# A change to a kernel

A Trainium2 kernel in raw Bass. Each change is traced through the code before it is run; then its result is given, and at the end why.

## The inputs

The reference program's inputs, by name, type and shape:

~~~text
L0_attn_x: float32 [8, 1024, 256]
L0_attn_w_qkva: float32 [768, 256]
L0_attn_gamma: float32 [256]
L0_ffn_router_w: float32 [256, 8]
L0_ffn_w0_kernel: float32 [8, 256, 1368]
L0_ffn_w1_kernel: float32 [8, 256, 1368]
L0_ffn_wo_kernel: float32 [8, 1368, 256]
~~~

## The kernel

This version passes the check below. Parts that the changes do not touch are left out, as marked.

~~~python
from contextlib import ExitStack
import numpy as np
import concourse.bass as bass
from concourse import mybir
F32 = mybir.dt.float32
F32R = mybir.dt.float32r
BF16 = mybir.dt.bfloat16
I32 = mybir.dt.int32
ALU = mybir.AluOpType
ACT = mybir.ActivationFunctionType
AXX = mybir.AxisListType.X
P = 128
PREPARE = (5, 7)
LN_EPS = 1e-5
NORM_MIN = 1e-12
SCATTER_SPLIT = 2
FREE_MUL = 2
FREE_DOWN = 3
FREE_ROWS = 2
class Turn:
    def __init__(self, value):
        self.value = value
    def plus(self, n):
        return Turn(self.value + n)
    @property
    def parity(self):
        return self.value % 2
def wait(eng, sem, turn, per, more):
    if turn.value * per + more > 0:
        eng.wait_ge(sem, turn.value * per + more)
class Chain:
    def __init__(self, eng, sem, per):
        self.eng, self.sem, self.per = eng, sem, per
    def begin(self, turn, done=0):
        self.turn, self.n = turn, done
# ... lines 36 to 39 left out
    def end(self):
        assert self.n == self.per, (self.n, self.per)
def lines(ap):
    return ap.rearrange("p (i q c) -> p q i c", q=4, c=4)
def build(nc, x_in, w_qkva, gamma_in, router_in, w0_in, w1_in, wo_in, out):
    G, S, D = x_in.shape
    E, _, H = w0_in.shape
    CAP = (2 * S // E + 3) // 4 * 4
    KD = D // P
    TILES = S // P
    HT = TILES // 2
    T = HT * P
    NCH = 3 * D // P
    HC = -(-H // P)
    HLAST = H - (HC - 1) * P
    REC = 8
    GT1, GT2, EX1, TOK, SRC = range(5)
    ESLOTS = G * CAP
    NSLOT = E * ESLOTS
    FT = ESLOTS // T
    FJ = T // P
    NTOK = G * S
    UCOL = 2 * KD * P
    WCOL = UCOL + D
# ... lines 64 to 68 left out
    assert (G, KD, TILES, FT, T, FJ) == (8, 2, 8, 4, 512, 4) and E * 16 <= P
# ... lines 70 to 72 left out
    with ExitStack() as ctx:
        def sb(name, shape, dt=F32):
            return ctx.enter_context(nc.sbuf_tensor(name, shape, dt))
        def sem(name):
            return ctx.enter_context(nc.semaphore(name))
        xring = sb("xring", [P, XSLOTS * XG])
        rows2 = sb("rows2", [P, 2, FJ, D])
# ... lines 80 to 82 left out
        def ahead(name):
            sb(name + "_lead", [P, P - AHEAD - 4])
            tile = sb(name, [P, 2 * KD * T + 8], F32R)[:, 4:4 + 2 * KD * T]
# ... lines 86 to 91 left out
        sig = sb("sig", [P, KD, T])
        y = sb("y", [P, 2, KD, T])
        z = sb("z", [P, 2, KD, T])
        x2nT = sb("x2nT", [P, KD, T])
        whi = sb("whi", [P, HC, UCOL], F32R)
        wlo = sb("wlo", [P, HC, UCOL], F32R)
        wo = sb("wo", [P, HC, 2, D], F32R)
        stage = sb("stage", [P, STAGES, WCOL])
        hhi = sb("hhi", [P, 3, T], F32R)
        hlo = sb("hlo", [P, 3, T], F32R)
        ident = sb("ident", [P, P])
        before = sb("before", [P, P], BF16)
        ones = sb("ones", [P, P], BF16)
        router = sb("router", [P, KD, E])
        gamma = sb("gamma", [P, KD])
        halves = sb("halves", [P, 2, HT])
        rank = sb("rank", [P, E])
# ... lines 109 to 112 left out
        mv1 = sb("mv1", [P, 2, HT, 2])
        ve1 = sb("ve1", [P, 2, HT])
        sc1 = sb("sc1", [P, 2, 2, HT])
        nb1 = sb("nb1", [P, 2, 2, HT])
# ... lines 117 to 122 left out
        dl = sb("dl", [P, TILES, E])
        ex = sb("ex", [P, TILES, E])
        sm = sb("sm", [P, TILES])
        rs = sb("rs", [P, TILES])
        raw = sb("raw", [P, TILES, E])
        eq = sb("eq", [P, TILES, E])
        gate = sb("gate", [P, 2, TILES])
        top = sb("top", [P, 2, TILES])
        mask = sb("mask", [P, 2, TILES + 1, E], BF16)
        cnt1 = sb("cnt1", [P, E])
        pos = sb("pos", [P, 2, TILES, E])
# ... lines 134 to 136 left out
        part = sb("part", [P, FJ, D])
        gsel = sb("gsel", [P, 2, FJ])
        gslot = sb("gslot", [P, 2, FJ])
        records = sb("records", [P, 2, TILES, REC])
        slot_records = sb("slot_records", [P, FT, FJ, REC])
        fill = sb("fill", [P, 2, FJ, REC])
        zero = sb("zero", [P, D // P])
        wraw = rows[:, 0].rearrange("p j c -> p (j c)")[:, 0:NCH * D].rearrange("p (c d) -> p c d", c=NCH)
        ysb = xring[:, 0:2 * FJ * D].rearrange("p (b j c) -> p b j c", b=2, j=FJ)
        gel = sig
        hf = y[:, 0]
# ... lines 148 to 150 left out
        tC = bank[5:7]
        lg = bank[7][:, 0:TILES * E]
        cum = bank[7][:, 128:128 + 2 * (TILES + 1) * E].rearrange("p (k t e) -> p k t e", k=2, e=E)
        tot = cum[:, 0, TILES, :]
        tr = bank[0]
# ... lines 156 to 161 stand in the diff
            return bank[3]
        def y_half(e, t, j):
            if in_drain(e, t):
                return yb[j // 2][:, (j % 2) * D:(j % 2 + 1) * D]
            return yb[j][:, 0:D]
        def bank_user(e, t, hc):
            c = HC * t + hc
            return c - 1 if in_drain(e, t) or (e, t, hc) == (0, 2, 0) else c - 2
# ... lines 170 to 181 left out
        stats_chain1 = sem("stats_chain1")
# ... lines 183 to 186 left out
        stats1 = sem("stats1")
        pow1 = sem("pow1")
        fac1 = sem("fac1")
# ... lines 190 to 230 left out
        mul_done = sem("mul_done")
        h_hi = sem("h_hi")
        h_lo = sem("h_lo")
        down = sem("down")
        y_read = sem("y_read")
# ... lines 236 to 241 stand in the diff
            return xring[:, bass.ds(at, n * D)]
        def pipeline(stage_fn):
            for i in range(-2, G):
                stage_fn(Turn(i))
        before_last, last_group = Turn(G - 2), Turn(G - 1)
        SCATTERED = 16 * 2 * HT
        def wait_scattered(eng, g, h):
            if g.value >= 2:
                eng.wait_ge(scattered[h][g.parity], SCATTERED * (g.value // 2))
        def live(i, ahead):
            return 0 <= i.value + ahead < G
        def experts(eng, fn):
            for e in range(E):
                fn(e, e == E - 1)
        def weight_loads(sync, e, hc):
            n = P if hc < HC - 1 else HLAST
            c = slice(hc * P, hc * P + n)
            s = hc % STAGES
            for k, w in enumerate((w0_in, w1_in)):
# ... lines 261 to 267 left out
        assert HC == 11
# ... lines 269 to 274 left out
        def _(sync):
            def ring_half(g, h):
                at = (g.value % XSLOTS) * XG + h * HT * D
                return xring[:, bass.ds(at, HT * D)].rearrange("p (j c) -> p j c", j=HT)
            def load_x(g, h):
                if g.value >= XSLOTS:
                    wait(sync, x1_stored[h], g, 16, -16 * (XSLOTS - 1))
                    wait(sync, norm2, g, 2, -2 * XSLOTS + h + 1)
                wait(sync, x_loaded[h], g, 16, 0)
                sync.dma_start(
                    ring_half(g, h),
                    x_in[bass.ds(g.value, 1), h * T:(h + 1) * T, :].rearrange("o (j p) c -> p (o j) c", p=P),
                ).then_inc(x_loaded[h], 16)
            def store_x1(g, h):
                wait(sync, x1_done, g, 2, h + 1)
                wait(sync, x1_stored[h], g, 16, 0)
                sync.dma_start(
                    out[bass.ds(g.value, 1), h * T:(h + 1) * T, :].rearrange("o (j p) c -> p (o j) c", p=P),
# ... lines 293 to 298 left out
            def store_x2(g, h):
                wait(sync, norm2, g, 2, h + 1)
                wait(sync, x2_stored[h], g, 16, 0)
                at = g.parity * S + h * T
                sync.dma_start(x2_rows[g.value // 2][at:at + T, :].rearrange("(j p) c -> p j c", p=P),
                               rows[:, g.parity, h * HT:(h + 1) * HT, :]).then_inc(x2_stored[h], 16)
            def empty_slots():
                tile_slots = slots[0:NSLOT, :].rearrange("(e t p j) c -> t p e (j c)", e=E, t=FT, j=FJ)
                for t in range(FT):
                    src = fill[:, t // 2, :, :].rearrange("p j c -> p (j c)")
                    sync.dma_start(tile_slots[t], src.unsqueeze(1).to_broadcast([P, E, FJ * REC])).then_inc(emptied, 16)
# ... lines 310 to 319 stand in the diff
            for hc in range(STAGES):
                weight_loads(sync, 0, hc)
            load_x(Turn(2), 0)
            load_x(Turn(2), 1)
            sync.wait_ge(fill_made, 1)
            empty_slots()
            def step(i):
                for h in range(2):
                    store_x1(i.plus(-1), h)
                    store_x2(i.plus(-1), h)
                    if i.value + 2 < G:
                        load_x(i.plus(2), h)
            def load_records(e, t):
# ... lines 333 to 336 left out
                else:
                    sync.wait_ge(rows_free, FT * (e - 1) + t + 1 + FREE_ROWS)
                src = slots[0:NSLOT, :].rearrange("(e s) c -> e s c", e=E)[bass.ds(e, 1), t * T:(t + 1) * T, :]
# ... lines 340 to 342 left out
            step(Turn(1))
            first_weights(5, 7)
            step(Turn(2))
            first_weights(7, 9)
            step(Turn(3))
            first_weights(9, 11)
            step(Turn(4))
            load_records(0, 0)
            step(Turn(5))
            step(Turn(6))
            load_records(0, 1)
            step(Turn(G - 1))
            step(Turn(G))
# ... lines 356 to 358 left out
            def expert(e, last):
                for t in range(FT):
                    if e > 0 and t == 0:
                        load_records(e, FT - 1)
                    elif t > 0 and not last:
# ... lines 364 to 370 left out
        def _(pool):
            pool.sem_inc(rows_free, FREE_ROWS)
# ... lines 373 to 379 left out
            pool.memset(halves[:, :, :], -0.5)
# ... lines 381 to 385 left out
            pool.iota(fill[:, :, :, SRC].bitcast(I32), pattern=[[0, 2], [0, FJ]], base=2 * S, channel_multiplier=0)
            pool.iota(records[:, :, :, SRC].bitcast(I32), pattern=[[S, 2], [P, TILES]], base=0, channel_multiplier=1)
            pool.iota(fill[:, 0, :, TOK].bitcast(I32), pattern=[[1, FJ]], base=NTOK - T, channel_multiplier=FJ)
            pool.iota(fill[:, 1, :, TOK].bitcast(I32), pattern=[[1, FJ]], base=0,
                      channel_multiplier=FJ).then_inc(fill_made, 1)
            pool.iota(rank[:, :], pattern=[[-1, E]], base=E, channel_multiplier=0,
                      allow_small_or_imprecise_dtypes=True)
            pool.iota(dump[:, :, :].rearrange("p g t -> p (g t)"), pattern=[[P, 4 * TILES]], base=NSLOT, channel_multiplier=1,
                      allow_small_or_imprecise_dtypes=True)
            pool.iota(tokid[:, :], pattern=[[P, TILES]], base=0, channel_multiplier=1,
                      allow_small_or_imprecise_dtypes=True)
# ... lines 397 to 403 stand in the diff
                wait(pool, stats2, g, 2, h + 1)
                pool.tensor_tensor(sc2[:, h, :], ve2[:, h, :], halves[:, 0, :], ALU.pow).then_inc(pow2, 1)
            def scatter(g, a, b):
                if a == 0:
                    pool.wait_ge(emptied, 16 * 2 * FT)
# ... lines 409 to 414 left out
            def gather(e, t):
# ... lines 416 to 422 left out
                for j in range(FJ):
# ... lines 424 to 426 left out
            def step(i):
                A, C, Dg, late = (live(i, n) for n in (1, -1, -2, -3))
                if i.value == -2:
                    pool.wait_ge(consts_made, 1)
                if late:
                    scatter(i.plus(-3), SCATTER_SPLIT, SCATTER_SPLIT + 1)
                if A:
                    powers1(i.plus(1))
                if i.value == G - 1:
                    gather(0, 0)
                if C:
                    powers2(i.plus(-1), 0)
                if late:
                    scatter(i.plus(-3), SCATTER_SPLIT + 1, TILES - 1)
                if C:
                    powers2(i.plus(-1), 1)
                if late:
                    scatter(i.plus(-3), TILES - 1, TILES)
                if Dg:
                    scatter(i.plus(-2), 0, SCATTER_SPLIT)
            pipeline(step)
            gather(0, 1)
            scatter(Turn(G - 3), SCATTER_SPLIT, TILES)
            powers2(last_group, 0)
            powers2(last_group, 1)
            for h in range(2):
                pool.wait_ge(x1_stored[h], 16 * G)
            def expert(e, last):
                for t in range(FT):
                    if t + 2 < FT:
                        gather(e, t + 2)
                    elif not last:
# ... lines 459 to 461 left out
                    for j in range(FJ):
                        pool.wait_ge(y_read, FT * FJ * e + FJ * t + j + 1 + FJ)
# ... lines 464 to 466 left out
                    pool.wait_ge(added, 16 * FJ * FT * e + 16 * FJ * (t + 1))
                    pool.sem_inc(rows_free, 1)
# ... lines 469 to 472 left out
        def _(act):
            act.sem_inc(y_read, FJ)
            act.wait_ge(consts_made, 1)
            act.activation(nb2[:, 0, 0:1], halves[:, 0, 0:1], ACT.Sigmoid)
            def sigmoid(g, h, ch):
# ... lines 478 to 484 stand in the diff
                                          bias=nb1[:, g.parity, h, j:j + 1], scale=sc1[:, g.parity, h, j:j + 1])
                last.then_inc(norm1, 1)
            def split1(g, h):
                if g.value == 0:
                    act.wait_ge(consts_loaded, 32)
                wait(act, t1, g, 2, h + 1)
                for k in range(KD):
                    act.activation(xThi[:, h, k, :], tA[k][:, :], ACT.Copy, scale=gamma[:, k:k + 1]).then_inc(split_hi, 1)
# ... lines 493 to 500 left out
            def read_t2(g, h):
                wait(act, t2, g, 2, h + 1)
                wait(act, logits, g, 2, h)
                for k in range(KD):
                    act.activation(x2nT[:, k, :], tC[k][:, :], ACT.Copy).then_inc(x2nT_done, 1)
# ... lines 506 to 508 left out
            def projection_weights():
                act.wait_ge(wq_t, 1)
                for k in range(KD):
                    for a, b in ((0, 512), (512, NCH * P)):
                        act.activation(wThi[:, k, a:b], bank[2 + 2 * k + a // 512][:, 0:b - a],
                                       ACT.Copy).then_inc(wq_hi, 1)
            def first_weights(hc):
                staged(act, 0, hc)
                act.activation(whi[:, hc, :], stage[:, hc % STAGES, 0:UCOL], ACT.Copy)
                act.activation(wo[:, hc, 0, :], stage[:, hc % STAGES, UCOL:WCOL], ACT.Copy).then_inc(w_hi0, 1)
            def prepare(e, t, k):
                act.wait_ge(ft, KD * FT * e + KD * t + k + 1)
                act.activation(xThi[:, t % 2, k, :], tr[:, :], ACT.Copy).then_inc(fx_hi, 1)
            def step(i):
                A, B, C, Dg = live(i, 1), live(i, 0), live(i, -1), live(i, -2)
                first = first_chunks.get(i.value, ())
                if i.value == -1:
                    normalise1(Turn(0), 0)
                    projection_weights()
                    split1(Turn(0), 0)
                    normalise1(Turn(0), 1)
# ... lines 530 to 534 left out
                if Dg:
                    exponent(i.plus(-2))
                if B:
                    sigmoid(i, 0, 1)
                if C:
                    normalise2(i.plus(-1), 0)
                if A:
                    normalise1(i.plus(1), 0)
                if B:
                    sigmoid(i, 1, 0)
                if A:
                    split1(i.plus(1), 0)
                if i.value == G - 1:
                    wait(act, q_done, i, 4, 2)
                    prepare(0, 0, 0)
                if C:
                    read_t2(i.plus(-1), 0)
# ... lines 552 to 563 stand in the diff
            act.wait_ge(scan_done, 4 * G)
            def drain(t, hc):
                if (t, hc) == (0, 1):
                    exponent(before_last)
                if (t, hc) == (0, 7):
# ... lines 569 to 577 left out
            def next_weights(e, hc):
                staged(act, e + 1, hc)
                act.wait_ge(down, HC * FT * e + HC * (FT - 1) + hc + 1 + FREE_DOWN)
                act.activation(whi[:, hc, :], stage[:, hc % STAGES, 0:UCOL], ACT.Copy)
                act.activation(wo[:, hc, 0, :], stage[:, hc % STAGES, UCOL:WCOL], ACT.Copy).then_inc(w_hi, 1)
            def expert(e, last):
                for t in range(FT):
                    fetch = t == FT - 1 and not last
                    for hc in range(HC):
                        n = P if hc < HC - 1 else HLAST
                        c = HC * t + hc
                        act.wait_ge(up0, HC * FT * e + c + 1)
                        act.activation(gel[0:n, hc % 2, :], up_gate(e, t, hc)[0:n, :],
# ... lines 591 to 598 stand in the diff
                            drain(t, hc)
                        if fetch and hc >= 3:
                            next_weights(e, hc - 3)
                        if e > 0 and t == 0 and hc < 3:
                            next_weights(e - 1, HC - 3 + hc)
                    act.wait_ge(gate_done, FT * e + t + 1)
                    act.wait_ge(y_read, FJ * (FT * e + t + 1))
                    if (e, t) == (0, 0):
# ... lines 607 to 619 stand in the diff
                        else:
                            act.activation(part[:, j, :], yb[j][:, D:2 * D], ACT.Copy,
                                           scale=gslot[:, t % 2, j:j + 1]).then_inc(part_done, 1)
            experts(act, expert)
        @block.vector
        def _(dve):
            dve.sem_inc(w_split, HC)
            dve.sem_inc(mul_done, FREE_MUL)
            in_stats1 = Chain(dve, stats_chain1, 4)
            in_stats2 = Chain(dve, stats_chain2, 4)
            in_gate = Chain(dve, gate_chain, FT + 1)
            MIN_VAR = LN_EPS * NORM_MIN ** 2 / D
            def statistics1(g, h, a=0, b=HT):
# ... lines 633 to 635 left out
                if b == HT:
                    last.then_inc(stats_chain1, 1)
            def spread1(g, h):
                wait(dve, stats_chain1, g, 4, 2 * h + 1)
                for j in range(HT):
                    last = dve.bn_aggr(mv1[:, h, j, :], st1[:, h, j, :])
                last.then_inc(stats_chain1, 1)
            def variance1(g):
# ... lines 644 to 651 stand in the diff
                dve.scalar_tensor_tensor(out=xTlo[:, h, k, :], in0=tA[k][:, :], scalar=gamma[:, k:k + 1],
                                         in1=xThi[:, h, k, :].bitcast(F32), op0=ALU.mult,
                                         op1=ALU.subtract).then_inc(split_lo, 1)
            def scan(g, h, ch):
                n = 2 * h + ch + 1
                wait(dve, sig_done, g, 4, n)
                wait(dve, kv_done, g, 4, n)
                dve.tensor_tensor_scan(y[:, h, ch, :], sig[:, ch, :], pkv[:, :],
                                       0.0 if h == 0 else y[:, 0, ch, T - 1:T], ALU.mult, ALU.add).then_inc(scan_done, 1)
            def outputs(g, h, ch):
                n = 2 * h + ch + 1
                wait(dve, scan_done, g, 4, n)
                wait(dve, q_done, g, 4, n)
                wait(dve, back, g, 2, h - 1)
                dve.tensor_tensor(z[:, h, ch, :], pq[:, :], y[:, h, ch, :], ALU.mult).then_inc(z_done, 1)
# ... lines 667 to 686 left out
            def factors2(g, h):
                wait(dve, pow2, g, 2, h + 1)
                dve.scalar_tensor_tensor(out=nb2[:, h, :], in0=mv2[:, h, :, 0], scalar=-1.0, in1=sc2[:, h, :],
                                         op0=ALU.mult, op1=ALU.mult).then_inc(fac2, 1)
            def over_experts(ap):
                return ap.unsqueeze(2).to_broadcast([P, TILES, E])
            def flat(ap):
                return ap.rearrange("p t e -> p (t e)")
            lg3 = lg.rearrange("p (t e) -> p t e", e=E)
            ranks = rank[:, :].unsqueeze(1).to_broadcast([P, TILES, E])
# ... lines 697 to 700 left out
            def choice(g, n):
# ... lines 702 to 704 left out
                elif n == 2:
# ... lines 706 to 710 left out
                elif n == 1:
                    dve.tensor_tensor(dl[:, :, :], lg3, over_experts(mx[:, :]), ALU.subtract).then_inc(shifted, 1)
                elif n == 2:
                    dve.reduce_sum(sm[:, :], ex[:, :, :], AXX).then_inc(choose_chain, 1)
                elif n == 3:
                    dve.reciprocal(rs[:, :], sm[:, :]).then_inc(choose_chain, 1)
                elif n == 4:
                    dve.tensor_tensor(raw[:, :, :], ex[:, :, :], over_experts(rs[:, :]), ALU.mult).then_inc(choose_chain, 1)
                elif n in (5, 11):
                    dve.reduce_max(gate[:, k, :], p[:, :, :], AXX).then_inc(choose_chain, 1)
                elif n in (6, 12):
                    dve.tensor_tensor(eq[:, :, :], p[:, :, :], over_experts(gate[:, k, :]),
                                      ALU.is_equal).then_inc(choose_chain, 1)
                elif n in (7, 13):
                    dve.tensor_tensor(dl[:, :, :], eq[:, :, :], ranks, ALU.mult).then_inc(choose_chain, 1)
                elif n in (8, 14):
                    dve.reduce_max(top[:, k, :], dl[:, :, :], AXX).then_inc(choose_chain, 1)
                elif n == 9:
                    dve.tensor_tensor(first_mask, dl[:, :, :], over_experts(top[:, 0, :]),
                                      ALU.is_equal).then_inc(choose_chain, 1)
                elif n == 10:
                    dve.scalar_tensor_tensor(out=flat(ex[:, :, :]), in0=flat(first_mask), scalar=0.0,
                                             in1=flat(raw[:, :, :]), op0=ALU.is_equal,
                                             op1=ALU.mult).then_inc(choose_chain, 1)
# ... lines 735 to 740 left out
            def placing(g, n):
# ... lines 742 to 746 left out
                elif n == 1:
                    dve.tensor_tensor(pos[:, 0, :, :], cum[:, 0, 0:TILES, :], first_mask, ALU.mult)
                elif n == 2:
                    wait(dve, place_chain, g, 7, 1)
                    dve.tensor_tensor(pos[:, 1, :, :], cum[:, 1, 0:TILES, :],
                                      cnt1[:, :].unsqueeze(1).to_broadcast([P, TILES, E]),
                                      ALU.add).then_inc(cum_read, 1)
                elif n == 3:
                    wait(dve, cum_read, g, 1, 1)
                    dve.tensor_tensor(pos[:, 1, :, :], pos[:, 1, :, :], second_mask, ALU.mult).then_inc(place_chain, 1)
                elif n == 4:
# ... lines 758 to 760 left out
                elif n == 5:
# ... lines 762 to 764 left out
                    dve.scalar_tensor_tensor(out=row_gates, in0=psel[:, :, :], scalar=float(CAP), in1=gate[:, :, :],
                                             op0=ALU.is_lt, op1=ALU.mult).then_inc(place_chain, 1)
                elif n == 6:
                    dve.scalar_tensor_tensor(out=slotf[:, :, :], in0=top[:, :, :], scalar=-float(ESLOTS),
                                             in1=psel[:, :, :], op0=ALU.mult, op1=ALU.add).then_inc(place_chain, 1)
                elif n == 7:
                    wait(dve, place_chain, g, 7, 5)
                    dve.scalar_tensor_tensor(out=slotf[:, :, :].rearrange("p k t -> p (k t)"),
                                             in0=slotf[:, :, :].rearrange("p k t -> p (k t)"),
                                             scalar=float(E * ESLOTS + g.value * CAP), in1=dump[:, g.parity],
                                             op0=ALU.add, op1=ALU.subtract).then_inc(place_chain, 1)
                elif n == 8:
                    wait(dve, place_chain, g, 7, 6)
                    dve.scalar_tensor_tensor(out=slotf[:, :, :], in0=row_gates, scalar=0.0, in1=slotf[:, :, :],
                                             op0=ALU.not_equal, op1=ALU.mult).then_inc(place_chain, 1)
                elif n == 9:
# ... lines 781 to 783 left out
                elif n == 10:
                    dve.tensor_scalar(row[:, :, EX1], top[:, 0, :], -1.0, float(E), ALU.mult, ALU.add)
                else:
                    dve.tensor_scalar(row[:, :, TOK].bitcast(I32), tokid[:, :], float(g.value * S), None,
                                      ALU.add).then_inc(routed, 1)
            def projection_weights():
                for k in range(KD):
                    for m, (a, b) in enumerate(((0, 512), (512, NCH * P))):
# ... lines 792 to 794 left out
            def gates(e, t):
                dve.wait_ge(records_loaded[t], 16 * (e + 1))
                record = slot_records[:, t]
                dve.scalar_tensor_tensor(out=gsel[:, 0, :], in0=record[:, :, EX1], scalar=expert_no[:, :],
                                         in1=record[:, :, GT1], op0=ALU.is_equal, op1=ALU.mult)
                in_gate.begin(Turn(e), t)
                in_gate.link(dve.scalar_tensor_tensor(out=gsel[:, 1, :], in0=record[:, :, EX1],
                                                      scalar=expert_no[:, :], in1=record[:, :, GT2],
                                                      op0=ALU.not_equal, op1=ALU.mult))
                dve.tensor_tensor(gslot[:, t % 2, :], gsel[:, 0, :], gsel[:, 1, :], ALU.add).then_inc(gate_done, 1)
            def prepare(e, t, k):
                p = t % 2
                dve.wait_ge(fx_hi, KD * FT * e + KD * t + k + 1)
                dve.tensor_tensor(xTlo[:, p, k, :], tr[:, :], xThi[:, p, k, :].bitcast(F32),
                                  ALU.subtract).then_inc(fx_lo, 1)
            def first_weights(hc):
                dve.wait_ge(w_hi0, hc + 1)
                dve.tensor_tensor(wlo[:, hc, :], stage[:, hc % STAGES, 0:UCOL], whi[:, hc, :].bitcast(F32),
                                   ALU.subtract)
                dve.tensor_tensor(wo[:, hc, 1, :], stage[:, hc % STAGES, UCOL:WCOL], wo[:, hc, 0, :].bitcast(F32),
                                   ALU.subtract).then_inc(w_split0, 1)
# ... lines 816 to 826 stand in the diff
                statistics1(Turn(1), 0)
                spread1(Turn(1), 0)
            def step(i):
                S, A, B, C, Dg = (live(i, n) for n in (2, 1, 0, -1, -2))
                first, ahead, back1, back2 = i.plus(2), i.plus(1), i.plus(-1), i.plus(-2)
                if C:
                    residual(back1, 0, 0)
                    residual(back1, 0, 1)
                if A:
                    statistics1(ahead, 1)
                    spread1(ahead, 1)
                    variance1(ahead)
                if C:
                    for j in range(HT):
                        statistics2(back1, 0, j)
                    spread2(back1, 0)
                    variance2(back1, 0)
# ... lines 844 to 854 stand in the diff
                if Dg:
                    choose(back2, 3, 4)
                split1(i, 1, 1)
                if Dg:
                    choose(back2, 4, 5)
                scan(i, 0, 1)
                if Dg:
                    choose(back2, 5, 6)
                outputs(i, 0, 1)
                if Dg:
                    choose(back2, 6, 7)
                if C:
                    residual(back1, 1, 0)
                if Dg:
                    choose(back2, 7, 8)
                if C:
                    residual(back1, 1, 1)
                if Dg:
                    choose(back2, 8, 9)
                for j in range(HT):
                    if C:
                        statistics2(back1, 1, j)
                    if Dg:
                        choose(back2, 9 + j, 10 + j)
                if C:
                    spread2(back1, 1)
                if Dg:
                    choose(back2, 13, 14)
                if C:
                    variance2(back1, 1)
# ... lines 885 to 895 stand in the diff
                    split1(ahead, 0, 0)
                if Dg:
                    place(back2, 5, 7)
                if A:
                    split1(ahead, 0, 1)
                if i.value == G - 1:
                    gates(0, 0)
                    prepare(0, 0, 0)
# ... lines 904 to 907 left out
                if Dg:
                    place(back2, 8, 9)
                if S:
                    statistics1(first, 0, 2, HT)
                if Dg:
# ... lines 913 to 921 stand in the diff
            first_steps()
            for i in range(G):
                step(Turn(i))
            def drain(t, hc):
                if (t, hc) == (0, 0):
# ... lines 927 to 946 left out
                if (t, hc) == (0, 6):
                    factors2(last_group, 0)
# ... lines 949 to 956 left out
                if (t, hc) == (0, 8):
                    choose(before_last, 14, 16)
                    factors2(last_group, 1)
# ... lines 960 to 975 left out
            def rows_out(e, t):
                dve.wait_ge(rows_free, FT * e + t + 1)
                for j in range(FJ):
                    dve.wait_ge(part_done, FJ * (FT * e + t - 2) + j + 1)
                    dve.scalar_tensor_tensor(out=ysb[:, t % 2, j, :], in0=y_half(e, t, j),
                                             scalar=gslot[:, t % 2, j:j + 1], in1=part[:, j, :],
                                             op0=ALU.mult, op1=ALU.add).then_inc(y_read, 1)
            def next_weights(e, hc):
                dve.wait_ge(w_hi, HC * e + hc + 1)
                dve.tensor_tensor(wlo[:, hc, :], stage[:, hc % STAGES, 0:UCOL], whi[:, hc, :].bitcast(F32),
                                  ALU.subtract)
                dve.tensor_tensor(wo[:, hc, 1, :], stage[:, hc % STAGES, UCOL:WCOL], wo[:, hc, 0, :].bitcast(F32),
                                  ALU.subtract).then_inc(w_split, 1)
            def expert(e, last):
                for t in range(FT):
                    fetch = t == FT - 1 and not last
                    for hc in range(HC):
                        n = P if hc < HC - 1 else HLAST
                        c = HC * t + hc
                        dve.wait_ge(gelu_done, HC * FT * e + c + 1)
                        dve.wait_ge(up1, HC * FT * e + c + 1)
# ... lines 997 to 1003 stand in the diff
                        if hc == PREPARE[0] and t < FT - 1:
                            gates(e, t + 1)
                        elif hc == PREPARE[0] and not last:
                            in_gate.begin(Turn(e), FT)
                            in_gate.link(dve.tensor_scalar(expert_no[:, :], expert_no[:, :], 1.0, None, ALU.add))
                            gates(e + 1, 0)
                        if hc in PREPARE and (t < FT - 1 or not last):
                            prepare(*(e, t + 1) if t < FT - 1 else (e + 1, 0), PREPARE.index(hc))
                        if fetch and hc >= 3:
# ... lines 1013 to 1019 stand in the diff
        def _(pe):
            pe.sem_inc(down, FREE_DOWN)
            pe.wait_ge(consts_made, 1)
            PARTS = ((0, 0), (0, 1), (1, 0))
            def third(g, h, ch, part):
                n = 2 * h + ch
                if (g.value, n, part) == (0, 0, "a"):
# ... lines 1027 to 1031 left out
                elif part == "kv":
# ... lines 1033 to 1037 left out
            def project(dst, which, h, ch):
                cols = slice((which * KD + ch) * P, (which * KD + ch + 1) * P)
                for m, (wp, xp) in enumerate(PARTS):
                    for k in range(KD):
                        last = pe.matmul(lines(dst[:, :]), (wThi, wTlo)[wp][:, k, cols],
                                         lines((xThi, xTlo)[xp][:, h, k, :]),
# ... lines 1044 to 1063 left out
            def transpose2(g, h):
                wait(pe, norm2, g, 2, h + 1)
                if h == 0:
                    wait(pe, x1_done, g, 2, 2)
                else:
                    wait(pe, x2nT_done, g, 4, 2)
                for j in range(HT):
                    for k in range(KD):
                        last = pe.transpose(tC[k][:, j * P:(j + 1) * P], rows[:, g.parity, h * HT + j, k * P:(k + 1) * P], ident[:, :])
                last.then_inc(t2, 1)
            def route(g, h):
                wait(pe, x2nT_done, g, 4, 2 * h + 2)
                if (g.value, h) == (0, 0):
                    pe.wait_ge(consts_loaded, 32)
                wait(pe, cum_read, g, 1, 0)
                for j in range(HT):
                    for k in range(KD):
                        at = (h * HT + j) * E
                        last = pe.matmul(lg[:, at:at + E], x2nT[:, k, j * P:(j + 1) * P], router[:, k, :],
                                         start=k == 0, stop=k == KD - 1)
                last.then_inc(logits, 1)
            def count(g):
                wait(pe, masks, g, 1, 1)
                pe.matmul(cum, before[:, :], mask[:, :, :, :], start=True, stop=False)
                for t in range(TILES):
                    rest = TILES - t
                    last = pe.matmul(cum[:, :, t + 1:TILES + 1, :], ones[:, :],
                                     mask[:, :, t:t + 1, :].to_broadcast([P, 2, rest, E]),
# ... lines 1092 to 1099 left out
            def prepare(e, t, k):
                p = t % 2
                if k == 0:
                    pe.wait_ge(rows_loaded[p], 16 * FJ * (FT // 2 * e + t // 2 + 1))
                else:
                    pe.wait_ge(fx_lo, KD * FT * e + KD * t + k)
                for j in range(FJ):
                    last = pe.transpose(tr[:, j * P:(j + 1) * P], rows2[:, p, j, k * P:(k + 1) * P], ident[:, :])
                last.then_inc(ft, 1)
            def step(i):
                A, B, C, Dg = live(i, 1), live(i, 0), live(i, -1), live(i, -2)
                if i.value == -1:
                    transpose1(Turn(0), 0)
# ... lines 1113 to 1115 left out
                if C:
                    transpose_back(i.plus(-1), 0)
# ... lines 1118 to 1120 left out
                if Dg:
                    route(i.plus(-2), 1)
                third(i, 0, 0, "q")
                third(i, 0, 1, "a")
                if C:
                    transpose_back(i.plus(-1), 1)
# ... lines 1127 to 1130 left out
                if A:
                    transpose1(i.plus(1), 0)
                if i.value == G - 1:
                    wait(pe, split_lo, i, 4, 4)
                    prepare(0, 0, 0)
                third(i, 1, 0, "q")
                if C:
                    transpose2(i.plus(-1), 0)
                if Dg:
                    count(i.plus(-2))
                third(i, 1, 1, "a")
# ... lines 1142 to 1151 stand in the diff
                if (t, hc) == (0, 0):
                    route(before_last, 1)
                if (t, hc) == (0, 1):
                    transpose_back(last_group, 0)
                if (t, hc) == (0, 3):
# ... lines 1157 to 1169 left out
            def up_chunk(e, t, hc):
# ... lines 1171 to 1175 left out
                user = bank_user(e, t, hc)
                if HC * FT * e + user + 1 > 0:
                    pe.wait_ge(gelu_done, HC * FT * e + user + 1)
                else:
                    pe.wait_ge(sig_done, 4 * G)
                if (e, t, hc) == (0, 2, 1):
                    pe.wait_ge(x2nT_done, 4 * G)
                for m, (wp, xp) in enumerate(PARTS):
                    for k in range(KD):
                        at = k * P
                        last = pe.matmul(lines(up_gate(e, t, hc)[:, :]), (whi, wlo)[wp][:, hc, at:at + P],
                                         lines((xThi, xTlo)[xp][:, t % 2, k, :]),
                                         start=m == 0 and k == 0, stop=m == 2 and k == KD - 1)
                last.then_inc(up0, 1)
                if (e, t, hc) == (0, 0, 0):
                    pe.wait_ge(scan_done, 4 * G)
                else:
                    pe.wait_ge(mul_done, HC * FT * e + c + FREE_MUL)
                for m, (wp, xp) in enumerate(PARTS):
                    for k in range(KD):
                        at = (KD + k) * P
                        last = pe.matmul(lines(up_value(e, t, hc)[:, :]), (whi, wlo)[wp][:, hc, at:at + P],
# ... lines 1198 to 1205 stand in the diff
                if (e, t, hc) == (0, 0, 0):
                    pe.wait_ge(z_done, 4 * G)
# ... lines 1208 to 1228 stand in the diff
                        up_chunk(e, t, hc)
                        if hc in PREPARE and (t < FT - 1 or not last):
# ... lines 1231 to 1240 stand in the diff
        "L0_ffn_wo_kernel"]
def kernel(**inputs):
    import numpy as _np
    import concourse.bacc as _bacc
    from concourse import mybir as _mybir
# ... lines 1246 to 1256 left out
~~~

## The check

Each version is built for the chip and then run in the instruction-level simulator with its race detector on. The run must end, and the outputs must be finite and agree with the reference within bounds. A version can fail by a data race, a semaphore race, a deadlock, NaN or inf, wrong values, a read of memory that it has not written, or a refusal by the build. The simulator fills memory that was never written with NaN and refuses most reads of bytes that still belong to an earlier tile.

## Change 1, to the kernel above

~~~diff
--- before.py
+++ after.py
@@ -156,6 +156,19 @@
         yb = [bank[4], bank[1], bank[5], bank[7]]
         def in_drain(e, t):
             return e == 0 and t < 2
+        KEPT = range(5, HC)
+        SPARE = {5: 0, 6: 1, 7: 2}
+        assert (HC, KEPT[-1], UCOL) == (11, 10, T)
+        def final(e, t):
+            return e == E - 1 and t == FT - 1
+        def h_high(e, t, hc):
+            if final(e, t) and hc in SPARE:
+                return whi[:, SPARE[hc], :]
+            return hhi[:, hc % 3, :]
+        def h_low(e, t, hc):
+            if final(e, t) and hc in SPARE:
+                return wlo[:, SPARE[hc], :]
+            return hlo[:, hc % 3, :]
         def up_gate(e, t, hc):
             return bank[2] if (HC * t + hc) % 2 == 0 or in_drain(e, t) else bank[6]
         def up_value(e, t, hc):
@@ -236,6 +249,7 @@
         added = sem("added")
         rows_free = sem("rows_free")
         rows_done = sem("rows_done")
+        final_rows = sem("final_rows")
         block = ctx.enter_context(nc.Block())
         def xslot(g, h, j, n=1):
             at = (g.value % XSLOTS) * XG + (h * HT + j) * D
@@ -310,10 +324,10 @@
                     sync.dma_start(x2_rows[t][2 * S:2 * S + 1, :].rearrange("o (p c) -> p (o c)", p=P),
                                    zero[:, :]).then_inc(emptied, 16)
             load_x(Turn(0), 0)
-            load_x(Turn(0), 1)
             sync.dma_start(wraw, w_qkva.rearrange("(c p) d -> p c d", p=P)).then_inc(wq_loaded, 16)
             sync.dma_start(gamma[:, :], gamma_in.rearrange("(k p) -> p k", p=P),
                            allow_slow_non_contiguous=True).then_inc(consts_loaded, 16)
+            load_x(Turn(0), 1)
             sync.dma_start(router[:, :, :], router_in.rearrange("(k p) e -> p k e", p=P)).then_inc(consts_loaded, 16)
             load_x(Turn(1), 0)
             load_x(Turn(1), 1)
@@ -397,7 +411,12 @@
             pool.memset(mask[:, :, TILES, :], 0.0)
             pool.memset(expert_no[:, :], 0.0).then_inc(consts_made, 1)
             def powers1(g):
-                wait(pool, stats1, g, 1, 1)
+                if g.value == 0:
+                    for h in range(2):
+                        pool.wait_ge(stats1, h + 1)
+                        pool.tensor_tensor(sc1[:, 0, h, :], ve1[:, h, :], halves[:, h, :], ALU.pow).then_inc(pow1, 1)
+                    return
+                wait(pool, stats1, g, 1, 2)
                 flat = [a.rearrange("p h j -> p (h j)") for a in (sc1[:, g.parity], ve1[:, :, :], halves[:, :, :])]
                 pool.tensor_tensor(flat[0], flat[1], flat[2], ALU.pow).then_inc(pow1, 1)
             def powers2(g, h):
@@ -478,7 +497,10 @@
                 wait(act, a_done, g, 4, 2 * h + ch + 1)
                 act.activation(sig[:, ch, :], pa[:, :], ACT.Sigmoid).then_inc(sig_done, 1)
             def normalise1(g, h):
-                wait(act, fac1, g, 1, 1)
+                if g.value == 0:
+                    act.wait_ge(fac1, h + 1)
+                else:
+                    wait(act, fac1, g, 1, 2)
                 wait(act, t1, g, 2, h)
                 for j in range(HT):
                     last = act.activation(xn[:, j, :], xslot(g, h, j), ACT.Identity,
@@ -552,12 +574,12 @@
                     normalise2(i.plus(-1), 1)
                 if B:
                     sigmoid(i, 1, 1)
+                if i.value == G - 1:
+                    prepare(0, 0, 1)
                 if C:
                     read_t2(i.plus(-1), 1)
                 if A:
                     normalise1(i.plus(1), 1)
-                if i.value == G - 1:
-                    prepare(0, 0, 1)
                 for hc in first:
                     first_weights(hc)
             pipeline(step)
@@ -591,8 +613,11 @@
                                        ACT.Gelu_apprx_tanh).then_inc(gelu_done, 1)
                         act.wait_ge(mul_done, HC * FT * e + c + 1 + FREE_MUL)
                         user = c - 3 if hc >= 3 else c - hc - HC + max(q for q in range(HC) if q % 3 == hc)
-                        act.wait_ge(down, HC * FT * e + user + 1 + FREE_DOWN)
-                        act.activation(hhi[0:n, hc % 3, :], hf[0:n, hc % 2, :], ACT.Copy).then_inc(h_hi, 1)
+                        if final(e, t) and hc in KEPT:
+                            user = c - 6
+                        if not (final(e, t) and hc in SPARE):
+                            act.wait_ge(down, HC * FT * e + user + 1 + FREE_DOWN)
+                        act.activation(h_high(e, t, hc)[0:n, :], hf[0:n, hc % 2, :], ACT.Copy).then_inc(h_hi, 1)
                         if hc in PREPARE and (t < FT - 1 or not last):
                             prepare(*(e, t + 1) if t < FT - 1 else (e + 1, 0), PREPARE.index(hc))
                         if e == 0:
@@ -607,13 +632,15 @@
                         for h in range(2):
                             act.wait_ge(x1_stored[h], 16 * G)
                     for j in range(FJ):
-                        if j == FJ - 1:
+                        if final(e, t):
+                            act.wait_ge(final_rows, j + 1)
+                        elif j == FJ - 1:
                             act.wait_ge(down, HC * FT * e + HC * (t + 1) + FREE_DOWN)
                         else:
                             filled = j // 2 * 2 + 2 if in_drain(e, t) else j + 1
                             act.wait_ge(rows_done, (FJ - 1) * (FT * e + t) + min(filled, FJ - 1))
-                        if in_drain(e, t):
-                            if j == FJ // 2:
+                        if in_drain(e, t) or final(e, t):
+                            if j == FJ // 2 and not final(e, t):
                                 act.wait_ge(down, HC * FT * e + HC * (t + 1) + FREE_DOWN)
                             act.activation(ysb[:, t % 2, j, :], y_half(e, t, j), ACT.Copy,
                                            scale=gslot[:, t % 2, j:j + 1]).then_inc(y_read, 1)
@@ -644,8 +671,15 @@
                 wait(dve, stats_chain1, g, 4, 4)
                 dve.tensor_scalar(ve1[:, :, :], mv1[:, :, :, 1], MIN_VAR, None, ALU.max).then_inc(stats1, 1)
             def factors1(g):
-                wait(dve, pow1, g, 1, 1)
+                wait(dve, pow1, g, 1, 2)
                 dve.scalar_tensor_tensor(out=nb1[:, g.parity], in0=mv1[:, :, :, 0], scalar=-1.0, in1=sc1[:, g.parity],
+                                         op0=ALU.mult, op1=ALU.mult).then_inc(fac1, 1)
+            def variance_first(h):
+                dve.wait_ge(stats_chain1, 2 * h + 2)
+                dve.tensor_scalar(ve1[:, h, :], mv1[:, h, :, 1], MIN_VAR, None, ALU.max).then_inc(stats1, 1)
+            def factors_first(h):
+                dve.wait_ge(pow1, h + 1)
+                dve.scalar_tensor_tensor(out=nb1[:, 0, h, :], in0=mv1[:, h, :, 0], scalar=-1.0, in1=sc1[:, 0, h, :],
                                          op0=ALU.mult, op1=ALU.mult).then_inc(fac1, 1)
             def split1(g, h, k):
                 wait(dve, split_hi, g, 4, 2 * h + k + 1)
@@ -816,11 +850,13 @@
             def first_steps():
                 statistics1(Turn(0), 0)
                 spread1(Turn(0), 0)
+                variance_first(0)
+                factors_first(0)
                 statistics1(Turn(0), 1)
                 spread1(Turn(0), 1)
-                variance1(Turn(0))
-                factors1(Turn(0))
+                variance_first(1)
                 projection_weights()
+                factors_first(1)
                 dve.wait_ge(consts_loaded, 32)
                 for k in range(KD):
                     split1(Turn(0), 0, k)
@@ -844,11 +880,14 @@
                 if Dg:
                     choose(back2, 0, 2)
                 scan(i, 0, 0)
+                if i.value == G - 1:
+                    outputs(i, 0, 0)
                 if C:
                     factors2(back1, 0)
                 if A:
                     factors1(ahead)
-                outputs(i, 0, 0)
+                if i.value < G - 1:
+                    outputs(i, 0, 0)
                 if Dg:
                     choose(back2, 2, 3)
                 split1(i, 1, 0)
@@ -885,11 +924,11 @@
                 if Dg:
                     choose(back2, 14, 16)
                 scan(i, 1, 0)
-                if C:
-                    factors2(back1, 1)
                 if Dg:
                     place(back2, 0, 4)
                 outputs(i, 1, 0)
+                if C:
+                    factors2(back1, 1)
                 if Dg:
                     place(back2, 4, 5)
                 if A:
@@ -913,9 +952,9 @@
                     place(back2, 9, 12)
                 if S:
                     spread1(first, 0)
+                scan(i, 1, 1)
                 for hc in first_chunks.get(i.value - 1, ()):
                     first_weights(hc)
-                scan(i, 1, 1)
                 if i.value == G - 1:
                     prepare(0, 0, 1)
                 outputs(i, 1, 1)
@@ -997,7 +1036,7 @@
                         dve.tensor_tensor(hf[0:n, hc % 2, :], up_value(e, t, hc)[0:n, :], gel[0:n, hc % 2, :],
                                           ALU.mult).then_inc(mul_done, 1)
                         dve.wait_ge(h_hi, HC * FT * e + c + 1)
-                        dve.tensor_tensor(hlo[0:n, hc % 3, :], hf[0:n, hc % 2, :], hhi[0:n, hc % 3, :].bitcast(F32),
+                        dve.tensor_tensor(h_low(e, t, hc)[0:n, :], hf[0:n, hc % 2, :], h_high(e, t, hc)[0:n, :].bitcast(F32),
                                           ALU.subtract).then_inc(h_lo, 1)
                         if e == 0:
                             drain(t, hc)
@@ -1013,7 +1052,7 @@
                             next_weights(e, hc - 3)
                         if e > 0 and t == 0 and hc < 3:
                             next_weights(e - 1, HC - 3 + hc)
-                    if not in_drain(e, t):
+                    if not (in_drain(e, t) or final(e, t)):
                         rows_out(e, t)
             experts(dve, expert)
         @block.tensor
@@ -1142,10 +1181,10 @@
                 if C:
                     route(i.plus(-1), 0)
                 third(i, 1, 1, "kv")
-                if C:
-                    transpose2(i.plus(-1), 1)
                 if i.value == G - 1:
                     prepare(0, 0, 1)
+                if C:
+                    transpose2(i.plus(-1), 1)
                 third(i, 1, 1, "q")
             pipeline(step)
             def drain(t, hc):
@@ -1198,8 +1237,21 @@
                                          lines((xThi, xTlo)[xp][:, t % 2, k, :]),
                                          start=m == 0 and k == 0, stop=m == 2 and k == KD - 1)
                 last.then_inc(up1, 1)
+            def down_block(e, t, hc, j):
+                n = P if hc < HC - 1 else HLAST
+                high, low = (h(e, t, hc)[0:n, j * P:(j + 1) * P] for h in (h_high, h_low))
+                end = hc == HC - 1
+                if in_drain(e, t) or final(e, t):
+                    pe.matmul(lines(y_half(e, t, j)), high, lines(wo[0:n, hc, 0, :]),
+                              start=hc == 0 and (final(e, t) or j % 2 == 0), stop=False, skip_group_check=True)
+                    pe.matmul(lines(y_half(e, t, j)), high, lines(wo[0:n, hc, 1, :]),
+                              start=False, stop=False, skip_group_check=True)
+                else:
+                    pe.matmul(lines(yb[j][:, :]), high, lines(wo[0:n, hc, :, :].rearrange("p s c -> p (s c)")),
+                              start=hc == 0, stop=end, skip_group_check=True)
+                return pe.matmul(lines(y_half(e, t, j)), low, lines(wo[0:n, hc, 0, :]),
+                                 start=False, stop=end, skip_group_check=True)
             def down_chunk(e, t, hc):
-                n = P if hc < HC - 1 else HLAST
                 pe.wait_ge(h_lo, HC * FT * e + HC * t + hc + 1)
                 if hc == 0:
                     pe.wait_ge(y_read, FT * FJ * e + FJ * t + FJ)
@@ -1208,21 +1260,22 @@
                 if (e, t, hc) == (0, 2, 0):
                     pe.wait_ge(cum_read, G)
                 for j in range(FJ):
-                    high, low = (h[0:n, hc % 3, j * P:(j + 1) * P] for h in (hhi, hlo))
-                    end = hc == HC - 1
-                    if in_drain(e, t):
-                        pe.matmul(lines(y_half(e, t, j)), high, lines(wo[0:n, hc, 0, :]),
-                                  start=hc == 0 and j % 2 == 0, stop=False, skip_group_check=True)
-                        pe.matmul(lines(y_half(e, t, j)), high, lines(wo[0:n, hc, 1, :]),
-                                  start=False, stop=False, skip_group_check=True)
-                    else:
-                        pe.matmul(lines(yb[j][:, :]), high, lines(wo[0:n, hc, :, :].rearrange("p s c -> p (s c)")),
-                                  start=hc == 0, stop=end, skip_group_check=True)
-                    last = pe.matmul(lines(y_half(e, t, j)), low, lines(wo[0:n, hc, 0, :]),
-                                     start=False, stop=end, skip_group_check=True)
-                    if end and j < FJ - 1:
+                    last = down_block(e, t, hc, j)
+                    if hc == HC - 1 and j < FJ - 1:
                         last.then_inc(rows_done, 1)
                 last.then_inc(down, 1)
+            def down_rows():
+                e, t = E - 1, FT - 1
+                done = HC * FT * e + HC * t
+                pe.wait_ge(h_lo, done + HC - 1)
+                for j, chunks in ((0, KEPT[:-1]), (1, KEPT[:3])):
+                    for hc in chunks:
+                        down_block(e, t, hc, j)
+                pe.wait_ge(h_lo, done + HC)
+                for j, chunks in enumerate((KEPT[-1:], KEPT[3:], KEPT, KEPT)):
+                    for hc in chunks:
+                        last = down_block(e, t, hc, j)
+                    last.then_inc(final_rows, 1)
             def expert(e, last):
                 for t in range(FT):
                     for hc in range(HC):
@@ -1231,10 +1284,13 @@
                             prepare(*(e, t + 1) if t < FT - 1 else (e + 1, 0), PREPARE.index(hc))
                         if e == 0:
                             drain(t, hc)
-                        if hc >= 2:
+                        if hc >= 2 and not (final(e, t) and hc - 2 in KEPT):
                             down_chunk(e, t, hc - 2)
-                    for hc in range(HC - 2, HC):
-                        down_chunk(e, t, hc)
+                    if final(e, t):
+                        down_rows()
+                    else:
+                        for hc in range(HC - 2, HC):
+                            down_chunk(e, t, hc)
             experts(pe, expert)
     return nc
 _INS = ["L0_attn_x", "L0_attn_w_qkva", "L0_attn_gamma", "L0_ffn_router_w", "L0_ffn_w0_kernel", "L0_ffn_w1_kernel",
~~~

### Trace

1. The hunks, in order.
 - Helpers `final`, `h_high`, `h_low`, with `KEPT`=5..10 and `SPARE` mapping hc 5,6,7 to `whi`/`wlo` chunks 0,1,2.
 - New semaphore `final_rows`.
 - Sync: `load_x(Turn(0), 1)` now follows the `wraw` and `gamma` loads.
 - Pool `powers1`: two halves for g=0, `stats1` threshold g+2 afterwards.
 - ACT `normalise1`: `fac1` thresholds.
 - ACT: `prepare(0,0,1)` before `read_t2(i-1,1)`.
 - ACT expert: `h_high` target and altered `down` wait; in the final tile ACT writes all of `ysb`.
 - DVE: `variance_first`, `factors_first`, `first_steps`; moved `outputs`, `factors2`, `scan`; `h_low`; `rows_out` skipped for the final tile.
 - PE: `prepare(0,0,1)` before `transpose2`; `down_block`, `down_rows`.

2. Do the first-group counts agree? `stats_chain1` goes 1, 2, 3, 4. `variance_first(h)` waits for 2h+2, so 2 then 4. `stats1`, `pow1` and `fac1` reach 2 in group 0 and g+2 after group g. Pool waits `wait(pool, stats1, g, 1, 2)`, which is 3 for g=1 and 9 for g=7. DVE and ACT use the same form. `ve1[:, 1]` may be written while Pool reads `ve1[:, 0]`, and these bytes are disjoint. `variance1(Turn(1))` overwrites `ve1` only after `factors_first(1)` waited for `pow1` 2. The counts agree.

3. Can the start deadlock? DVE `projection_weights` needs ACT's weight copies. ACT reaches them after `normalise1(0,0)`, which needs `fac1` 1, and that is produced before DVE's `projection_weights`. ACT's later `normalise1(0,1)` needs `fac1` 2, which `factors_first(1)` supplies. Pool needs `stats1` 2, issued before `projection_weights`. No cycle. In the sync reorder, the first-load wait `wait(sync, x_loaded[h], g, 16, 0)` is empty at g=0, and consumers of `consts_loaded` wait for the full 32.

4. Does the moved `prepare(0,0,1)` stall or overwrite bank 0? PE waits `fx_lo` 1, which DVE gives after reading `tr`, and DVE itself waited `fx_hi` 1. Both readers of bank 0 are finished. ACT then waits `ft` 2. `transpose2(6,1)` follows on PE and `read_t2(6,1)` on ACT, the same order on both. `xThi[:, 0]` is free by the earlier `q_done` wait of 4i+2. Closed.

5. Do the moved DVE calls form a cycle? At i=7 `outputs(i,0,0)` needs the first q projection, issued on PE ahead of `transpose2(6,0)`, so `factors2(6,0)` is not needed first. `factors2(back1,1)` now follows `place(...,0,4)` and `outputs(i,1,0)`. These need q(1,0) and `count`, which PE issues after at most `norm2` of half 0. ACT's `normalise2(...,1)` comes after `read_t2(...,0)`. `scan(i,1,1)` needs a sigmoid that does not depend on this step's DVE weight splits. No printed dependency points backwards.

6. Are the spare weight chunks free? UCOL=512=T, and both tensors are F32R. ACT writes `whi[:,0]` at final hc=5 after `up0` for chunk 5. The Trainium skill's TensorE page states that matmuls complete in program order, so both projections of chunk 0 have ended. DVE writes `wlo[:,0]` after `up1` for chunk 5. Chunks 6 and 7 behave likewise. `next_weights` is off in the final tile. Closed.

7. Are the ring slots of `hhi` right? Final hc=8 uses slot 2, last used by hc 2. hc=9 uses slot 0 (hc 3), and hc=10 uses slot 1 (hc 4). `user = c - 6` names exactly these. PE runs `down_chunk` 0..4 at hc=2..6, so the wait for chunk 4 is met without `down_rows`. `hlo` follows through `h_hi`.

8. Is every final product added once? j=0 takes 5..9, then 10. j=1 takes 5..7, then 8..10. j=2 and j=3 take 5..10. `start` is true at hc=0 for each of the four distinct banks 4, 1, 5, 7, and all three products land in columns 0:D. `final_rows` rises 1..4, each after the last matmul of its bank. ACT reads bank j after `final_rows` j+1, so no bank is shared with a running matmul.

9. What left with `rows_out` in the final tile? Its first line is `dve.wait_ge(rows_free, FT * e + t + 1)`, the guard for overwriting `ysb[:, t % 2]`. Is it replaced on ACT? The lines ahead of ACT's write wait for `gate_done`, for `y_read` at `FJ * (FT * e + t + 1)`, and for `final_rows`. The `x1_stored` wait is only for (0,0). None is `rows_free` or `added`.

10. Does another chain supply it? Let n = 4E-1 be the final tile. `ysb[:, 1]` was last filled for tile n-2 (t=1) and is the source of that tile's Pool add DMAs. Pool signals their end by `wait_ge(added, ...)` and then `sem_inc(rows_free, 1)`. `rows_free` starts at 2, so the DMAs of tile n-2 are covered only at value n+1. ACT's `y_read` wait covers DVE's `rows_out` of tile n-1, which waited for `rows_free` n: 2+k ≥ n gives tiles 0..n-3 only. That is one tile short.

11. Could the gather path carry it? The gather of tile n is issued by Pool as `gather(e, t + 2)` at t=1, before the adds of tile n-2 are even issued, so `rows_loaded` orders nothing after them. `load_records(E-1, 3)` waits for `rows_free` 4(E-2)+3+1+2, which covers tile n-4. Pool's y_read wait runs the other way, from writer to DMA. The adds of tile n-1 follow `added` for n-2, but ACT waits on nothing after them. PE's `y_read` wait at hc=0 reaches no further than tile n-1's readers. Lines inside `up_chunk` and `gather` are left out; no printed line there closes the gap.

12. Is the pattern covered by the drain tiles? There ACT writes `ysb[0]` after `x1_stored`, and `ysb[1]` has no earlier add DMA. The final tile reuses a buffer, so that case differs.

13. Forecast: the start-up counts, moved calls, spare chunks and partial sums hold. The fault that stands is ACT writing `ysb[:, 1, j]` with nothing ordering it after tile n-2's DMA reads of the same bytes. A whole tile of work separates them in time, so values would probably come out right, but the race detector should report the missing order. What could still rescue it is a wait in the omitted lines.

Verdict before the run: it fails with a data race (chance of passing: 22 in 100).

### Result

The version failed with a data race.

~~~text
RaceCondition: Single-core race (core 0)
WRITE(xring) without proper synchronization with prior op READ(xring) that updates added to 1872, but this WRITE only waited on added >= 1856. The prior op is SDMA packets on SWDGE queue 0 (qPoolDynamic) engines 0,1,2,3,4,5,6,7,8,9,10,11,12,13,14,15 (#372 on engine 0).
Prior Instruction I-2088 :  PL DMACopy out=[dt.float32@out_0_set:[[256, 8192], [1, 256]]] in=[dt.float32@xring_set+1024:[[6144, 128], [1, 256]], dt.int32@slot_records_set+35:[[128, 128], [1, 1]], R[Pool_last_index_2086]] queue=qPoolDynamic mode=Copy oob_is_err=True cce_op=AluOpType.add single_packet=False ant_dge_precooked=False  update:S[added]+=16
Current Instruction I-5086 : ACT Activation wait:S[final_rows]>=1 out=[dt.float32@xring_set+1024:[[6144, 128], [1, 256]]] in=[dt.float32@bank4_set:[[512, 128], [1, 256]], 0, dt.float32@gslot_set+4:[[8, 128], [1, 1]], 0] func=ActivationFunctionType.Copy  update:S[y_read]++1
~~~

## Trying a fix

Steps 9 and 10 found it: I-5086 is ACT's final-tile `ysb` write, I-2088 tile 29's first add; 64 · 29 + 16 = 1872, against 1856 waited. ACT needs `rows_free` at `FT * e + t + 1`, which DVE's skipped `rows_out` supplied, once before the loop's four writes.

~~~diff
--- before.py
+++ after.py
@@ -632,4 +632,6 @@
                         for h in range(2):
                             act.wait_ge(x1_stored[h], 16 * G)
+                    if final(e, t):
+                        act.wait_ge(rows_free, FT * e + t + 1)
                     for j in range(FJ):
                         if final(e, t):
~~~

The threshold is 32 in tile 31. With the initial 2, it needs 30 Pool increments, so tile 29's adds have ended before all four ACT writes. Those increments need only tiles up to 29, whose rows do not depend on this wait, so no cycle appears. The later increment follows on Pool. The remaining risk is a second fault at the tail, in left-out lines or in the final `y_read` counts; the traced counts make that small. Chance of passing: 91 in 100.

The patched version passed the check.

The run confirms that the restored `rows_free` wait closes the reported race and that the check finds no second fault behind it; the patched version was not run on a chip. The patch cures the fault. It gives up only ACT's freedom to fill `ysb` before tile 29's adds have ended, which the passing kernel did not allow DVE either. The change's other hunks passed together; none was tested alone.

## Why change 1 failed

An engine's write to bytes of a buffer has to be ordered after the end of every earlier DMA that reads those bytes. The rule is in the message. Before the change, the wait at the head of `rows_out` kept it for the final tile, because Pool raises `rows_free` only after waiting for `added`. The Trainium skill's architecture page, which calls unsynchronised concurrent access to the same memory a real hazard, extends it to a chip. If tile 29's DMA lagged, it would read final-tile rows and add them at the wrong places. Visible corruption was not shown by a run, and is unlikely, given the tile of work between.

The trace in hindsight. The forecast was right, and by the true cause. Steps 9 and 10 decided it, and both hold. Step 11's closing words rested on left-out lines in `up_chunk` and `gather`; the message, with its bound on `added`, settles that they supply no order. Step 13's doubt about a rescuing wait is settled in the same way. Step 2 is wrong that `ve1[:, 1]` may be written while Pool reads `ve1[:, 0]`: `factors_first(0)` stands before `variance_first(1)` on DVE and waits for `pow1` 1, so Pool's first power has ended by then. The counts in that step hold. That the patched version differs only by the `rows_free` wait supports the conclusions of steps 2 to 8 as far as the check goes.

To carry over. When a buffer's last write moves to another engine and the old writer's block is skipped, list the waits that leave with it. Recount whether the new writer's inherited order reaches every earlier DMA that reads the bytes it writes, or stops one tile earlier.
